# A change to a kernel

A Trainium2 kernel in raw Bass for eight cores. Each change is traced through the code before it is run; then its result is given, and at the end why.

## The inputs

The reference program's inputs, by name, type and shape, before any split over the cores:

~~~text
L0_attn_x: float32 [4, 2048, 256]
L0_attn_mask: bool [512, 512]
L0_attn_Wq: float32 [256, 256]
L0_attn_bq: float32 [256]
L0_attn_Wk: float32 [256, 256]
L0_attn_bk: float32 [256]
L0_attn_Wv: float32 [256, 256]
L0_attn_bv: float32 [256]
L0_attn_Wo: float32 [256, 256]
L0_attn_bo: float32 [256]
L0_ffn_w_gate: float32 [704, 256]
L0_ffn_w_up: float32 [704, 256]
L0_ffn_w_down: float32 [256, 704]
L0_c: float32 [4, 256]
L0_wmod: float32 [256, 1536]
~~~

## The kernel

This version passes the check below. Parts that the changes do not touch are left out, as marked.

~~~python
from contextlib import ExitStack
import concourse.bass as bass
from concourse import mybir
ALU = mybir.AluOpType
ACT = mybir.ActivationFunctionType
F32 = mybir.dt.float32
F32R = mybir.dt.float32r
AX_X = mybir.AxisListType.X
CORES = 8
P = 128
D = 256
COLUMNS = 17
DC = D // P
HEADS, DH = 16, 16
HPC = HEADS // DC
RG = 4
RW = P // RG
SETS = HEADS // RG
VE = DH + 1
FF = 704
FC = (FF + P - 1) // P
FL = FF - (FC - 1) * P
BLK = 16
SEQ = 2048
PAST = SEQ // 2 // P
OWN = SEQ // 2 // P
TILES = PAST + OWN
GT = 4
GW = GT * P
GROUPS = TILES // GT
LN_EPS = 1e-5
ATT_EPS = 1e-6
SIX = 1.0 / 6.0
TINY = 1e-12
ROUND_K = float(2 ** 22 - 4)
ROUND_C = float(2 ** 22 + 4)
TIE = 1.0 + 2.0 ** -22
HALF = FF // 2
UNITS = FC + 2 * DC
FFN_SLOT = TILES
FFN_LEAD = 4
GAIN_SLOT = 5
LAST_SLOT = FFN_SLOT + OWN + 3
SCALE_IN, DIVIDE_IN, ROUND_IN, FINISH_IN = ({k + lag: [k] for k in range(FC)} for lag in range(-1, 3))
# ... lines 45 to 47 left out
ABS_IN = dict(ROUND_IN)
WEIGHT_JOBS_IN = {4: [("gu", 0, 0, 0)], 5: [("gu", 0, 1, 0), ("gu", 0, 0, 1)], 6: [("gu", 0, 1, 1)], 7: [("gu", 1, 0, 0)],
                  8: [("gu", 1, 1, 0)], 9: [("gu", 1, 0, 1), ("gu", 1, 1, 1)], 11: [("wd", 0)], 13: [("wd", 1)], 14: [("wd", 2)]}
STATS_IN, NORM_IN = {0: 2, 1: 3}, {3: 2, 6: 3}
WARM_UP = 18
WEIGHT_JOBS = [job for s in sorted(WEIGHT_JOBS_IN) for job in WEIGHT_JOBS_IN[s]]
GU_JOBS = sum(job[0] == "gu" for job in WEIGHT_JOBS)
WD_JOBS = len(WEIGHT_JOBS) - GU_JOBS
def blocks(ap):
    return ap.rearrange("p (n b) -> p n b", b=BLK)
def per_block(ap, n):
    return ap.unsqueeze(2).broadcast_to([ap.shape[0], n, BLK])
def is_own(t):
    return PAST <= t < TILES
NO_JOBS = [[], [], [], []]
def front_jobs(s):
    g = s // GT + 1
    if g >= GROUPS:
        return None, NO_JOBS
    jobs = [[], [], ["xT0", "xT1"], []], [["q0"], [], ["q1", "k0"], ["k1"]], [["v0"], [], ["v1", "kt0"], ["kt1"]]
    return g, {1: jobs[0], 2: jobs[1] if g * GT >= PAST else NO_JOBS, 3: jobs[2] if g * GT >= PAST else NO_JOBS}.get(s % GT, NO_JOBS)
def work_banks():
    bank, turn = {}, 0
# ... lines 71 to 89 left out
def adaln_block(nc, x_first, x_own, columns, kv_bias, rows_in, wqkvT, woT_in, w_gate, w_up, w_down, wmod, out):
    x_tiles = (x_first.rearrange("(s p) d -> p s d", p=P), x_own.rearrange("(s p) d -> p s d", p=P))
    out_tiles = out.rearrange("(s p) d -> p s d", p=P)
    JOBS, BANK = work_banks()
    with ExitStack() as ctx:
        prep = ExitStack()
        def sb(name, shape, dtype=F32, stack=ctx):
            return stack.enter_context(nc.sbuf_tensor(name, shape, dtype))
        def sem(name):
            return ctx.enter_context(nc.semaphore(name))
        X = sb("X", [P, OWN, D])
# ... lines 101 to 104 left out
        ident = sb("ident", [P, P])
# ... lines 106 to 114 left out
        mod_f = sb("mod_f", [P, 4])
        causal = sb("causal", [P, P])
        minus_one = sb("minus_one", [P, 1])
        bnst, mv = sb("bnst", [P, GT, 6]), sb("mv", [P, GROUPS, GT, 2])
        var_eps, rstd, nmr = (sb(n, [P, GROUPS, GT]) for n in ("var_eps", "rstd", "nmr"))
        xn = sb("xn", [P, GT, D])
        hT = sb("hT", [P, 2, DC, GW])
        hqTH, hqTL = (sb(n, [P, 2, FC, P], F32R) for n in ("hqTH", "hqTL"))
        ex = sb("ex", [P, 2, GW])
        ek = sb("ek", [P, 2, D])
        phiT = sb("phiT", [P, 2, 4, GW])
        q_one = sb("q_one", [P, 2, DC, 2, P])
        ktok = sb("ktok", [P, 2, GT, D])
        vext = sb("vext", [P, 2, GT, HEADS, VE])
        sT = sb("sT", [P, 2, HEADS, P])
        state = sb("state", [P, 2, SETS, RG, RW])
        numT_sb = sb("numT_sb", [P, SETS, P])
        den, rden = sb("den", [P, HEADS]), sb("rden", [P, HEADS])
        merged = sb("merged", [P, 2, D])
        mergedT = sb("mergedT", [P, 2, DC, P])
        bnst1, mv1 = sb("bnst1", [P, 2, 6]), sb("mv1", [P, 2, 2])
        var_eps1 = sb("var_eps1", [P, 2])
        x_past = phiT[:].rearrange("p a c n -> p (a c n)")[:, 0:PAST * D].rearrange("p (t d) -> p t d", d=D)
        raw_gu = sb("raw_gu", [P, 2 * FC, D], stack=prep)
        raw_d = sb("raw_d", [P, DC, FF], stack=prep)
        wmod_sb = sb("wmod_sb", [P, DC, 6 * D], stack=prep)
        wo_raw = sb("wo_raw", [P, DC, D], stack=prep)
        siluT = sb("siluT", [P, DC], stack=prep)
        silu_rep = sb("silu_rep", [P, DC, P], stack=prep)
        brow = sb("brow", [2, 2 * D], stack=prep)
        ones, onesR = sb("ones", [2, P], stack=prep), sb("onesR", [2, P], F32R, prep)
# ... lines 146 to 155 left out
        NX, NH = D // BLK, FF // BLK
        FA = FC // 2
# ... lines 158 to 164 left out
        banks = ctx.enter_context(nc.psum_tensor("banks", [P, 8, 512], F32))
        score = banks[:, 0:4].rearrange("p b (h n) -> p b h n", n=P)
        numT = banks[:, 4, :].rearrange("p (j n) -> p j n", j=SETS)
        numer = banks[:, 4, :].rearrange("p (h e) -> p h e", e=RW)
        state_sum = banks[:, 5, 0:HEADS * VE].rearrange("p (c h e) -> p c h e", c=DC, e=VE)
        gu_ps = [banks[:, 3 * p:3 * p + 3].rearrange("p b n -> p (b n)") for p in range(2)]
        xT_ps = [banks[:, 3 * p, 0:D].rearrange("p (c n) -> p c n", c=DC) for p in range(2)]
        hTb_ps = [banks[:, 3 * p + 1, 0:(FC - FA) * P] for p in range(2)]
        hTa_ps, y_ps = banks[:, 6, 0:FA * P], banks[:, 7, 0:D]
        ha_ps = [gu_ps[p][:, 1024 - FA * P:1024 - FA * P + FF] for p in range(2)]
        in_x = [sem(f"in_x{g}") for g in range(GROUPS)]
        in_small, in_bias, in_rows, in_kv, in_q, in_wo, in_d = (
            sem(n) for n in ("in_small", "in_bias", "in_rows", "in_kv", "in_q", "in_wo", "in_d"))
        in_gu = [sem("in_gate"), sem("in_up")]
        in_mod = [sem(f"in_mod{j}") for j in range(2)]
        names = """consts zeroed silu_ready bqk_ready onecol_ready mod_full mod_ready kvb_ready
            kvbH_ready kvb_step kvb_parts_ready gain_full gain_step gain_ready rows_full rows_ready gabo_step gabo_ready
            wo_ready absmax_ready scale_ready nsc_ready rcp_ready v_ready a_ready s_ready q_ready wq_ready
            weights_full weightsH_ready guL_ready wdL_ready""".split()
        W = {n: sem("w_" + n) for n in names}
        names = """bn_ready stats_ready ve_ready rstd_ready nmr_ready xn_ready xT_ready hT_ready
            kvproj_ready vpast_ready kpast_ready qk_ready negative_ready exp_ready phi_ready q_one_ready
            v_full vext_ready kt_ready ktok_ready score_ready maskA_ready copyB_ready maskB_ready
            padded numT_ready numTsb_ready numer_ready den_ready rden_ready merged_ready kv_ready state_ready mT_ready mergedT_ready y_ready xg_ready
            x1_ready bn1_ready mv1_ready var1_ready rstd1_ready nmr1_ready""".split()
        S = {n: sem("att_" + n) for n in names}
        names = """xn xc h2 xmax xsc xnsc xr xv xa xs xqn xq xT xTH xTL gu sg h hmax hsc hnsc hr hv ha hs hqn hq hTa hTb
            hqTHa hqTHb hqTLa hqTLb y out pad""".split()
        F = {n: sem("f_" + n + "_ready") for n in names}
        stored = sem("stored")
        def after(engine, semaphore, count):
            if count > 0:
                engine.wait_ge(semaphore, count)
        units = [raw_gu[:, 2 * u:2 * u + 2, :].rearrange("p j d -> p (j d)") for u in range(FC)]
        units += [raw_d[:, r, HALF * n:HALF * n + HALF] for n in range(2) for r in range(DC)]
        width = [u.shape[1] for u in units]
        def weight_parts(job):
            if job[0] == "wd":
                k = 2 * job[1]
                if k + 2 < FC:
                    return "wd", [(P, 0, k), (P, D, k + 1)]
                return "wd", [(P, 0, k), (FL, D, k + 1)]
            _, m, kc, part = job
            w = 512 if part == 0 else FF - 512
            return "gu", (kc, m * FF + 512 * part, w)
        def last_of_part(n):
            return max([m + 1 for m in range(n) if WEIGHT_JOBS[m][3] == WEIGHT_JOBS[n][3]], default=0)
        def phi_of(t):
            return phiT[:, (t // GT) % 2, :, (t % GT) * P:(t % GT + 1) * P]
        def work(*job):
            return banks[:, BANK[job], :]
        def x_of(t):
            return X[:, t - PAST, :] if t >= PAST else x_past[:, t, :]
        QK = ("q0", "q1", "k0", "k1")
        def pieces(T):
            return ((0, FA * P), (FA * P, FF)) if T in (0, OWN - 1) else ((0, FF),)
        def made(T, piece=None):
            if T < 0:
                return 0
            return sum(len(pieces(t)) for t in range(T)) + (len(pieces(T)) if piece is None else piece + 1)
        block = ctx.enter_context(nc.Block())
        @block.sync
        def _(sp):
            def load_x(g):
                half, at = divmod(GT * g, PAST)
                target = (x_past, X)[half]
                sp.dma_start(target[:, at:at + GT, :], x_tiles[half][:, at:at + GT, :]).then_inc(in_x[g], 16)
            def load_gu(m, w):
                sp.dma_start(raw_gu[:, FC * m:FC * m + FC - 1, :],
                             w[0:(FC - 1) * P, :].rearrange("(j p) d -> p j d", p=P)).then_inc(in_gu[m], 16)
                sp.dma_start(raw_gu[0:FL, FC * m + FC - 1, :], w[(FC - 1) * P:FF, :]).then_inc(in_gu[m], 16)
# ... lines 236 to 248 left out
            for T in range(OWN):
                sp.wait_ge(F["out"], T + 1)
                sp.dma_start(out_tiles[:, T, :], X[:, T, :]).then_inc(stored, 16)
            sp.wait_ge(stored, 16 * OWN)
        @block.gpsimd
        def _(pool):
            def constants():
                for m in range(2):
                    nc.gpsimd.memset(raw_gu[FL:P, FC * m + FC - 1, :], 0.0).then_inc(W["zeroed"], 1)
                pool.wait_ge(W["zeroed"], 2)
                nc.gpsimd.memset(ident[:], 0.0).then_inc(W["consts"], 1)
                nc.gpsimd.memset(causal[:], 1.0).then_inc(W["consts"], 1)
                nc.gpsimd.memset(mhalf[:], -0.5).then_inc(W["consts"], 1)
                nc.gpsimd.memset(ones[:], 1.0).then_inc(W["consts"], 1)
                nc.gpsimd.memset(minus_one[:], -1.0).then_inc(W["consts"], 1)
                nc.gpsimd.memset(state[:].rearrange("p a j r e -> p (a j r e)"), 0.0).then_inc(S["padded"], 1)
                pool.wait_ge(W["consts"], 5)
                nc.gpsimd.affine_select(out=ident[:], in_=ident[:], compare_op=ALU.not_equal, fill=1.0,
                                        base=0, pattern=[[-1, P]], channel_multiplier=1).then_inc(W["consts"], 1)
                nc.gpsimd.affine_select(out=causal[:], in_=causal[:], compare_op=ALU.is_ge, fill=0.0,
                                        base=0, pattern=[[1, P]], channel_multiplier=-1).then_inc(W["consts"], 1)
            def front_rstd(g):
                pool.wait_ge(S["ve_ready"], g + 1)
                nc.gpsimd.tensor_tensor(rstd[:, g], var_eps[:, g], mhalf[:], ALU.pow).then_inc(S["rstd_ready"], 1)
            def fp4_divide(k):
                n = width[k] // BLK
                pool.wait_ge(W["rcp_ready"], k + 1)
                after(pool, W["q_ready"], k - 1)
                nc.gpsimd.tensor_tensor(blocks(qv[:, k % 2, 0:width[k]]), blocks(units[k]),
                                        per_block(rcp[:, k, 0:n], n), ALU.mult).then_inc(W["v_ready"], 1)
            def fp4_scale(k):
                n = width[k] // BLK
                pool.wait_ge(W["absmax_ready"], k + 1)
                nc.gpsimd.tensor_scalar(nsc[:, k, 0:n], amax[:, k, 0:n], -SIX, -TINY, ALU.mult, ALU.min).then_inc(W["nsc_ready"], 1)
                if k >= FC:
                    r = (k - FC) % DC
# ... lines 285 to 292 left out
            def weights_low(job):
                n = WEIGHT_JOBS.index(job)
                kc, lo, w = weight_parts(job)[1]
                pool.wait_ge(W["weightsH_ready"], n + 1)
                nc.gpsimd.tensor_tensor(guL[:, kc, lo:lo + w], gu_whole[:, lo % FF:lo % FF + w], guH[:, kc, lo:lo + w],
                                        ALU.subtract).then_inc(W["guL_ready"], 1)
            def output_weights():
                pool.wait_ge(in_wo, 16)
                pool.wait_ge(in_rows, 16)
                pool.wait_ge(W["gabo_step"], 3)
                nc.gpsimd.tensor_tensor(woT[:], wo_raw[:], ga_row[:].unsqueeze(1).broadcast_to([P, DC, D]),
                                        ALU.mult).then_inc(W["wo_ready"], 1)
                nc.gpsimd.tensor_tensor(gabo[:], bo_row, ga_row[:], ALU.mult).then_inc(W["gabo_ready"], 1)
            def attention(s):
                if is_own(s):
                    u = s - PAST
                    b = sT[:, u % 2, HPC:HEADS]
                    pool.wait_ge(S["copyB_ready"], u + 1)
                    nc.gpsimd.affine_select(out=b, in_=b, compare_op=ALU.is_ge, fill=0.0, base=0,
                                            pattern=[[0, HPC], [1, P]], channel_multiplier=-1).then_inc(S["maskB_ready"], 1)
                if is_own(s - 3) and (s - 3) % 2:
                    n, two = (s - 3 - PAST) // 2 + 1, slice(s - 4 - PAST, s - 2 - PAST)
                    pool.wait_ge(S["var1_ready"], n)
                    nc.gpsimd.tensor_tensor(rstd1[:, two], var_eps1[:], mhalf[:, 0:2], ALU.pow).then_inc(S["rstd1_ready"], 1)
            def feed_forward(T):
                def there(ahead):
                    return 0 <= T + ahead < OWN
                if there(2):
                    x, t = T % 2, (T + 2) % 4
                    nc.gpsimd.tensor_scalar(xnsc[:, t, :], xmax[:, t, :], -SIX, -TINY, ALU.mult, ALU.min).then_inc(F["xnsc"], 1)
                    pool.wait_ge(F["xqn"], T + 3)
                    after(pool, F["xT"], T + 1)
# ... lines 325 to 333 left out
                if there(-1):
                    p, t = (T - 1) % 2, (T - 1) % 4
                    if T == 1:
                        nc.gpsimd.memset(ha[:, :, FF:FC * P], 0.0).then_inc(F["pad"], 1)
                    nc.gpsimd.tensor_scalar(hnsc[:, t, :], hmax[:, t, :], -SIX, -TINY, ALU.mult, ALU.min).then_inc(F["hnsc"], 1)
                    pool.wait_ge(F["hnsc"], T)
                    for n, (lo, hi) in enumerate(pieces(T - 1)):
# ... lines 341 to 344 left out
                if there(4):
                    x = T % 2
                    pool.wait_ge(F["xn"], T + 5)
                    nc.gpsimd.tensor_tensor(xc[:, x, :], f_xn[:, x, :], cb_row[:], ALU.mult).then_inc(F["xc"], 1)
                    pool.wait_ge(F["xc"], T + 5)
                    nc.gpsimd.tensor_tensor(h2[:, T % 4, :], xc[:, x, :], sb_row[:], ALU.add).then_inc(F["h2"], 1)
                if there(0):
                    for n, (lo, hi) in enumerate(pieces(T)):
# ... lines 353 to 360 left out
            for s in range(-1, LAST_SLOT):
# ... lines 362 to 374 left out
                if is_own(s - 1):
                    pool.wait_ge(S["xn_ready"], (s - 1) // GT * GT + GT)
                    pool.wait_ge(W["gabo_ready"], 1)
                    nc.gpsimd.tensor_tensor(x_of(s - 1), x_of(s - 1), gabo[:], ALU.add).then_inc(S["xg_ready"], 1)
                if s >= FFN_SLOT - FFN_LEAD:
                    if s == FFN_SLOT - FFN_LEAD:
# ... lines 381 to 387 left out
        def _(act):
            def loads():
                act.dma_start(small[:], columns).then_inc(in_small, 16)
                act.dma_start(brow[:], kv_bias).then_inc(in_bias, 16)
            def condition():
                act.wait_ge(in_small, 16)
                nc.scalar.activation(siluT[:], cT, ACT.Silu).then_inc(W["silu_ready"], 1)
                nc.scalar.activation(silu_rep[:], cT.unsqueeze(2).broadcast_to([P, DC, P]), ACT.Silu).then_inc(W["silu_ready"], 1)
            def biases_high():
                act.wait_ge(W["kvb_ready"], 1)
                act.wait_ge(W["consts"], 5)
                nc.scalar.activation(kvbH[:], brow[:], ACT.Copy)
                nc.scalar.activation(onesR[:], ones[:], ACT.Copy).then_inc(W["kvbH_ready"], 1)
            def rows(n):
                act.wait_ge(W["rows_full"], n + 1)
                b = work("rows", n)
                if n == 0:
                    nc.scalar.activation(ga_row[:], b[:, 0:D], ACT.Copy)
                    nc.scalar.activation(sb_row[:], b[:, D:2 * D], ACT.Copy).then_inc(W["rows_ready"], 1)
                else:
                    nc.scalar.activation(cb_row[:], b[:, 0:D], ACT.Copy, bias=1.0).then_inc(W["rows_ready"], 1)
            def fp4_abs(k):
                act.wait_ge(W["v_ready"], k + 1)
                after(act, W["wq_ready"], k - 1)
                nc.scalar.activation(qa[:, k % 2, 0:width[k]], qv[:, k % 2, 0:width[k]], ACT.Abs,
                                     scale=ROUND_K).then_inc(W["a_ready"], 1)
# ... lines 414 to 427 left out
            def norm(g):
                act.wait_ge(S["nmr_ready"], g)
                act.wait_ge(in_x[g], 16)
                after(act, S["xT_ready"], 2 * g)
                for k in range(GT):
                    nc.scalar.activation(xn[:, k, :], x_of(GT * g + k), ACT.Identity, scale=rstd[:, g, k:k + 1],
                                         bias=nmr[:, g, k:k + 1]).then_inc(S["xn_ready"], 1)
            def modulate(g, ch):
                act.wait_ge(S["xT_ready"], 2 * g + ch + 1)
                if g == 0:
                    act.wait_ge(W["mod_ready"], 1)
                if g >= 2:
                    act.wait_ge(S["kvproj_ready"], GT * (g - 1))
                nc.scalar.activation(hT[:, g % 2, ch, :], work("front", g, f"xT{ch}"), ACT.Identity,
                                     scale=mod_f[:, 2 + ch:3 + ch], bias=mod_f[:, ch:ch + 1]).then_inc(S["hT_ready"], 1)
            def past_values(t):
                par, k = (t // GT) % 2, t % GT
                b = work("kv", t)
                act.wait_ge(S["kvproj_ready"], t + 1)
                after(act, S["kpast_ready"], t - 1)
                nc.scalar.activation(ek[:, t % 2, :], b[:, 0:D], ACT.Exp, bias=minus_one[:, 0:1])
                nc.scalar.activation(vext[:, par, k, :, 0:DH], b[:, D:2 * D].rearrange("p (h e) -> p h e", e=DH), ACT.Identity,
                                     scale=flag).then_inc(S["vpast_ready"], 1)
            def negative(g, j):
                n = 4 * (g - PAST // GT)
                act.wait_ge(S["qk_ready"], n + j + 1)
                if n + j == 0:
                    act.wait_ge(W["bqk_ready"], 1)
                after(act, S["phi_ready"], n - 1 + j)
                nc.scalar.activation(ex[:, j % 2, :], work("front", g, QK[j]), ACT.Relu,
                                     scale=-1.0, bias=bqkn[:, j:j + 1]).then_inc(S["negative_ready"], 1)
            def exponential(g, j):
                act.wait_ge(S["negative_ready"], 4 * (g - PAST // GT) + j + 1)
                nc.scalar.activation(ex[:, j % 2, :], ex[:, j % 2, :], ACT.Exp, scale=-1.0).then_inc(S["exp_ready"], 1)
            def queries_by_parity(t):
                u = t - PAST
                act.wait_ge(S["phi_ready"], 4 * (u // GT) + 4)
                after(act, S["score_ready"], u - 1)
                for e in range(2):
                    last = nc.scalar.activation(q_one[:, u % 2, :, e, :], phi_of(t)[:, 0:2, :], ACT.Identity, scale=parity[:, e:e + 1])
                last.then_inc(S["q_one_ready"], 1)
            def keys(g, j):
                act.wait_ge(S["kt_ready"], 2 * (g - PAST // GT) + j + 1)
                nc.scalar.activation(ktok[:, g % 2, 2 * j:2 * j + 2, :],
                                     work("front", g, f"kt{j}").rearrange("p (t d) -> p t d", t=2),
                                     ACT.Copy).then_inc(S["ktok_ready"], 1)
            def attention(s):
# ... lines 475 to 484 left out
                if is_own(s):
                    u = s - PAST
                    act.wait_ge(S["score_ready"], u + 1)
                    nc.scalar.activation(sT[:, u % 2, HPC:HEADS].rearrange("p h n -> p (h n)"),
                                         banks[:, 2:4].rearrange("p b n -> p (b n)"), ACT.Copy).then_inc(S["copyB_ready"], 1)
                if "q0" in jobs:
                    exponential(g, 0)
                if is_own(s - 2):
                    u = s - 2 - PAST
                    act.wait_ge(S["mT_ready"], u + 1)
                    nc.scalar.activation(mergedT[:, u % 2].rearrange("p c n -> p (c n)"), work("mT", s - 2)[:, 0:D],
                                         ACT.Copy).then_inc(S["mergedT_ready"], 1)
                if is_own(s - 1):
                    u = s - 1 - PAST
                    act.wait_ge(S["numT_ready"], u + 1)
                    after(act, S["numer_ready"], u)
                    nc.scalar.activation(numT_sb[:], numT, ACT.Copy).then_inc(S["numTsb_ready"], 1)
                if "xT0" in jobs:
                    modulate(g, 0)
# ... lines 504 to 512 left out
                def there(ahead):
                    return 0 <= T + ahead < OWN
# ... lines 515 to 567 left out
        def _(pe):
            emptied = [None] * 8
            def take(bank, until):
                if emptied[bank] is not None:
                    pe.wait_ge(*emptied[bank])
                emptied[bank] = until
                return banks[:, bank, :]
            def mod_columns(b, chunks):
                for n, j in enumerate(chunks):
                    for kc in range(DC):
                        last = nc.tensor.matmul(b[:, n:n + 1], wmod_sb[:, kc, j * P:(j + 1) * P], siluT[:, kc:kc + 1],
                                                start=(kc == 0), stop=(kc == DC - 1))
                return last
# ... lines 581 to 619 left out
            def past_projection(t):
# ... lines 621 to 629 left out
                if t == 0:
                    pe.wait_ge(W["kvb_parts_ready"], 1)
                nc.tensor.matmul(b, onesR[:], kvb_parts[:], start=False, stop=True).then_inc(S["kvproj_ready"], 1)
            def front(g, job):
                bank, o = BANK[("front", g, job)], g - PAST // GT
                if job in ("xT0", "xT1"):
                    ch = int(job[2])
                    b = take(bank, (S["hT_ready"], 2 * g + (ch + 1 if g else DC)))
                    if g == 0:
                        pe.wait_ge(W["consts"], 7)
                    for k in range(GT):
                        pe.wait_ge(S["xn_ready"], GT * g + k + 1)
                        last = nc.tensor.transpose(b[:, k * P:(k + 1) * P], xn[:, k, ch * P:(ch + 1) * P], ident[:])
                    last.then_inc(S["xT_ready"], 1)
                elif job in QK:
                    j = QK.index(job)
                    b = take(bank, (S["phi_ready"], 4 * o + j + 1))
                    if j == 0:
                        pe.wait_ge(S["hT_ready"], 2 * g + 2)
                        pe.wait_ge(in_q, 16)
                    for kc in range(DC):
                        last = nc.tensor.matmul(b, wqkv[:, kc, j * P:(j + 1) * P], hT[:, g % 2, kc, :],
                                                start=(kc == 0), stop=(kc == DC - 1))
                    last.then_inc(S["qk_ready"], 1)
                elif job in ("v0", "v1"):
                    j = int(job[1])
                    b = take(bank, (S["vext_ready"], 2 * o + j + 1))
                    for k in range(2):
                        tok = slice((2 * j + k) * P, (2 * j + k + 1) * P)
                        for kc in range(DC):
                            last = nc.tensor.matmul(b[:, k * D:(k + 1) * D], hT[:, g % 2, kc, tok], wqkv[:, kc, 2 * D:3 * D],
                                                    start=(kc == 0), stop=(kc == DC - 1))
                    last.then_inc(S["v_full"], 1)
                else:
                    j = int(job[2])
                    b = take(bank, (S["ktok_ready"], 2 * o + j + 1))
                    pe.wait_ge(S["phi_ready"], 4 * o + 4)
                    for k in range(2):
                        for ch in range(DC):
                            last = nc.tensor.transpose(b[:, k * D + ch * P:k * D + (ch + 1) * P],
                                                       phiT[:, g % 2, 2 + ch, (2 * j + k) * P:(2 * j + k + 1) * P], ident[:])
                    last.then_inc(S["kt_ready"], 1)
            def scores(t):
                for ch in range(DC):
                    for r in range(RG):
                        rows = slice(32 * r, 32 * r + 32)
                        last = nc.tensor.matmul(score[:, r, 2 * ch:2 * ch + 2, :].rearrange("p h n -> p (h n)"),
                                                phi_of(t)[rows, 2 + ch, :], q_one[rows, (t - PAST) % 2, ch].rearrange("p e n -> p (e n)"))
                last.then_inc(S["score_ready"], 1)
            def numerators(t):
                u, par, k = t - PAST, (t // GT) % 2, t % GT
                pe.wait_ge(S["state_ready"], u + 1)
                if k == 0:
                    pe.wait_ge(S["vext_ready"], 2 * (u // GT) + 2)
                after(pe, S["merged_ready"], u)
                for j in range(SETS):
                    nc.tensor.matmul(numT[:, j, :], state[:, u % 2, j].rearrange("p r e -> p (r e)"),
                                     phiT[:, par, j * RG // HPC, k * P:(k + 1) * P],
                                     start=(j == 0), stop=False, skip_group_check=True)
                pe.wait_ge(S["maskA_ready"], u + 1)
                for at in range(HEADS):
                    if at == HPC:
                        pe.wait_ge(S["maskB_ready"], u + 1)
                    head = HPC * (at // 2 % 2) + 2 * (at // 4) + at % 2
                    j, r = divmod(head, RG)
                    last = nc.tensor.matmul(numT[RW * r:RW * r + VE, j, :], vext[:, par, k, head, :], sT[:, u % 2, at, :],
                                            start=False, stop=(at == HEADS - 1), skip_group_check=True)
                last.then_inc(S["numT_ready"], 1)
            def numerators_by_token(t):
                u = t - PAST
                b = banks[:, 4, :]
                pe.wait_ge(S["numTsb_ready"], u + 1)
                for j in range(SETS):
                    last = nc.tensor.transpose(b[:, j * P:(j + 1) * P], numT_sb[:, j, :], ident[:])
                last.then_inc(S["numer_ready"], 1)
            def add_state(t):
                par, k = (t // GT) % 2, t % GT
                if t < PAST:
                    pe.wait_ge(S["kpast_ready"], t + 1)
                    if t == 0:
                        pe.wait_ge(W["onecol_ready"], 1)
                elif k == 0:
                    pe.wait_ge(S["vext_ready"], 2 * (t // GT - PAST // GT) + 2)
                    pe.wait_ge(S["ktok_ready"], 2 * (t // GT - PAST // GT) + 2)
                for ch in range(DC):
                    last = nc.tensor.matmul(state_sum[:, ch].rearrange("p h e -> p (h e)"), ktok[:, par, k, ch * P:(ch + 1) * P],
                                            vext[:, par, k, HPC * ch:HPC * (ch + 1), :].rearrange("p h e -> p (h e)"),
                                            start=(t == 0 and ch == 0), stop=(t == TILES - 2 and ch == DC - 1), skip_group_check=True)
                last.then_inc(S["kv_ready"], 1)
            def attention(s):
                g, jobs = front_jobs(s)
                own = is_own(s)
                if own:
                    u = s - PAST
                    for bank in (0, 1):
                        take(bank, (S["maskA_ready"], u + 1))
                    for bank in (2, 3):
                        take(bank, (S["copyB_ready"], u + 1))
                    pe.wait_ge(S["q_one_ready"], u + 1)
                    scores(s)
# ... lines 730 to 733 left out
                if is_own(s - 2):
                    u2 = s - 2 - PAST
                    b = take(BANK[("mT", s - 2)], (S["mergedT_ready"], u2 + 1))
                    pe.wait_ge(S["merged_ready"], u2 + 1)
                    for ch in range(DC):
                        last = nc.tensor.transpose(b[:, ch * P:(ch + 1) * P], merged[:, u2 % 2, ch * P:(ch + 1) * P], ident[:])
                    last.then_inc(S["mT_ready"], 1)
                if is_own(s - 1):
                    numerators(s - 1)
# ... lines 743 to 746 left out
                if is_own(s - 2):
                    b = take(BANK[("y", s - 2)], (S["x1_ready"], u2 + 1))
                    pe.wait_ge(S["mergedT_ready"], u2 + 1)
                    if u2 == 0:
                        pe.wait_ge(W["wo_ready"], 1)
                    for ch in range(DC):
                        last = nc.tensor.matmul(b[:, 0:D], mergedT[:, u2 % 2, ch, :], woT[:, ch, :],
                                                start=(ch == 0), stop=(ch == DC - 1))
                    last.then_inc(S["y_ready"], 1)
                if is_own(s - 1):
                    numerators_by_token(s - 1)
                for job in jobs[3]:
                    front(g, job)
            def feed_forward(T):
                def there(ahead):
                    return 0 <= T + ahead < OWN
# ... lines 763 to 804 left out
                if there(-1):
                    p = (T - 1) % 2
                    if T == 1:
                        pe.wait_ge(F["pad"], 1)
                    pe.wait_ge(F["hq"], made(T - 1, 0))
                    after(pe, F["hqTLb"], T - 1)
                    if T == 1:
                        take(6, None)
                    for f in range(FA):
                        last = nc.tensor.transpose(hTa_ps[:, f * P:(f + 1) * P], ha[:, p, f * P:(f + 1) * P], ident[:])
                    last.then_inc(F["hTa"], 1)
                    pe.wait_ge(F["hq"], made(T - 1))
                    for f in range(FA, FC):
                        last = nc.tensor.transpose(hTb_ps[p][:, (f - FA) * P:(f - FA + 1) * P], ha[:, p, f * P:(f + 1) * P], ident[:])
                    last.then_inc(F["hTb"], 1)
            pe.wait_ge(W["consts"], 7)
            for _ in range(WARM_UP):
                nc.tensor.matmul(banks[:, 7, 0:P], ident[:], causal[:], start=True, stop=True)
            for job in JOBS[-1]:
                if job[0] == "front":
                    front(0, job[2])
                else:
                    start_job(job)
            for s in range(0, LAST_SLOT):
                attention(s)
                for job in JOBS.get(s, []):
                    if job[0] in ("gain", "rows"):
                        start_job(job)
                    if job[0] == "weights":
                        weight_job(job)
                if s == TILES:
                    emptied[4], emptied[5] = (S["merged_ready"], OWN), (S["state_ready"], OWN)
                if s >= FFN_SLOT - FFN_LEAD:
                    feed_forward(s - FFN_SLOT)
        @block.vector
        def _(dve):
            def modulation():
                b = work("mod")
                dve.wait_ge(W["mod_full"], 1)
                nc.vector.tensor_copy(mod_f[:, 0:2], b[:, 0:2])
                nc.vector.tensor_scalar(mod_f[:, 2:4], b[:, 2:4], 1.0, None, ALU.add).then_inc(W["mod_ready"], 1)
            def biases():
                dve.wait_ge(in_bias, 16)
                nc.vector.tensor_scalar(brow[:, 0:D], brow[:, 0:D], 1.0, None, ALU.add).then_inc(W["kvb_ready"], 1)
                dve.wait_ge(in_small, 16)
                nc.vector.tensor_scalar(bqk1[:], bqk, 1.0, None, ALU.add)
                nc.vector.tensor_scalar(bqkn[:], bqk, -1.0, None, ALU.mult).then_inc(W["bqk_ready"], 1)
                nc.vector.tensor_copy(vext[:, :, :, :, DH:VE].rearrange("p a t h e -> p (a t) (h e)"),
                                      flag.unsqueeze(1).broadcast_to([P, 2 * GT, HEADS])).then_inc(W["onecol_ready"], 1)
            def biases_low():
                dve.wait_ge(W["kvbH_ready"], 1)
                dve.wait_ge(W["consts"], 7)
                nc.vector.tensor_tensor(kvb_rest[:], brow[:], kvbH[:], ALU.subtract).then_inc(W["kvb_step"], 1)
                dve.wait_ge(W["kvb_step"], 1)
                nc.vector.tensor_scalar(brow[:], kvbH[:], ident[0:2, 0:1], None, ALU.mult).then_inc(W["kvb_step"], 1)
                dve.wait_ge(W["kvb_step"], 2)
                nc.vector.scalar_tensor_tensor(out=kvb_parts[:], in0=kvb_rest[:], scalar=ident[0:2, 1:2], in1=brow[:],
                                               op0=ALU.mult, op1=ALU.add).then_inc(W["kvb_parts_ready"], 1)
            def guarded(g, w, step, done, first):
                nc.vector.tensor_scalar(gsign[:, 0:w], g, 0.0, 2.0, ALU.is_ge, ALU.mult)
                nc.vector.tensor_scalar(gabs[:, 0:w], g, -1.0, 0.25, ALU.mult, ALU.max).then_inc(step, 1)
                dve.wait_ge(step, first + 1)
                nc.vector.tensor_tensor(gabs[:, 0:w], gabs[:, 0:w], g, ALU.max).then_inc(step, 1)
                dve.wait_ge(step, first + 2)
                nc.vector.scalar_tensor_tensor(out=g, in0=gsign[:, 0:w], scalar=-1.0, in1=gabs[:, 0:w],
                                               op0=ALU.add, op1=ALU.mult).then_inc(done, 1)
            def gain_columns():
                dve.wait_ge(W["gain_full"], 1)
                nc.vector.tensor_copy(gains[:], work("gain")[:, 0:DC]).then_inc(W["gain_step"], 1)
                dve.wait_ge(W["gain_step"], 1)
                guarded(gains[:], DC, W["gain_step"], W["gain_ready"], 1)
            def gain_row():
                dve.wait_ge(W["rows_ready"], 1)
                dve.wait_ge(W["gain_ready"], 1)
                guarded(ga_row[:], D, W["gabo_step"], W["gabo_step"], 0)
            def fp4_scales(k):
# ... lines 881 to 886 left out
                nc.vector.tensor_reduce(amax[:, k, 0:n], blocks(units[k]), axis=AX_X, op=ALU.max,
                                        apply_absolute_value=True).then_inc(W["absmax_ready"], 1)
                dve.wait_ge(W["absmax_ready"], k + 1)
                nc.vector.tensor_scalar(sclr[:, k, 0:n], amax[:, k, 0:n], SIX * TIE, TINY, ALU.mult, ALU.max).then_inc(W["scale_ready"], 1)
                dve.wait_ge(W["scale_ready"], k + 1)
                nc.vector.reciprocal(rcp[:, k, 0:n], sclr[:, k, 0:n]).then_inc(W["rcp_ready"], 1)
            def fp4_round(k):
                w = width[k]
                dve.wait_ge(W["a_ready"], k + 1)
                after(dve, W["q_ready"], k)
                nc.vector.scalar_tensor_tensor(out=qs[:, 0:w], in0=qa[:, k % 2, 0:w], scalar=ROUND_C,
                                               in1=qv[:, k % 2, 0:w], op0=ALU.max, op1=ALU.add).then_inc(W["s_ready"], 1)
                dve.wait_ge(W["s_ready"], k + 1)
                nc.vector.scalar_tensor_tensor(out=qa[:, k % 2, 0:w], in0=qa[:, k % 2, 0:w], scalar=ROUND_C,
                                               in1=qs[:, 0:w], op0=ALU.max, op1=ALU.subtract).then_inc(W["q_ready"], 1)
            def weights_low(job):
                n = WEIGHT_JOBS.index(job)
                b = work("weights", *job)
                dve.wait_ge(W["weightsH_ready"], n + 1)
                for rows, col, k in weight_parts(job)[1]:
                    last = nc.vector.tensor_tensor(wdL[0:rows, k, :], b[0:rows, col:col + D], wdH[0:rows, k, :], ALU.subtract)
                last.then_inc(W["wdL_ready"], 1)
            def stats(g):
                dve.wait_ge(in_x[g], 16)
                after(dve, S["stats_ready"], g)
                for k in range(GT):
                    nc.vector.bn_stats(bnst[:, k, :], x_of(GT * g + k)).then_inc(S["bn_ready"], 1)
                dve.wait_ge(S["bn_ready"], 4 * g + 4)
                for k in range(GT):
                    last = nc.vector.bn_aggr(mv[:, g, k, :], bnst[:, k, :])
                last.then_inc(S["stats_ready"], 1)
                dve.wait_ge(S["stats_ready"], g + 1)
                nc.vector.tensor_scalar(var_eps[:, g], mv[:, g, :, 1], LN_EPS, None, ALU.add).then_inc(S["ve_ready"], 1)
            def norm_shift(g):
                dve.wait_ge(S["rstd_ready"], g + 1)
                nc.vector.scalar_tensor_tensor(out=nmr[:, g], in0=mv[:, g, :, 0], scalar=-1.0, in1=rstd[:, g],
                                               op0=ALU.mult, op1=ALU.mult).then_inc(S["nmr_ready"], 1)
            def first_norm():
                dve.wait_ge(S["rstd_ready"], 1)
                for k in range(GT):
                    nc.vector.tensor_scalar(xn[:, k, :], x_of(k), mv[:, 0, k, 0:1], rstd[:, 0, k:k + 1], ALU.subtract,
                                            ALU.mult).then_inc(S["xn_ready"], 1)
            def first_modulate():
                dve.wait_ge(S["xT_ready"], 2)
                dve.wait_ge(W["mod_ready"], 1)
                nc.vector.tensor_scalar(hT[:, 0, 1, :], work("front", 0, "xT1"), mod_f[:, 3:4], mod_f[:, 1:2], ALU.mult,
                                        ALU.add).then_inc(S["hT_ready"], 1)
            def past_keys(t):
                par, k = (t // GT) % 2, t % GT
                dve.wait_ge(S["vpast_ready"], t + 1)
                nc.vector.scalar_tensor_tensor(out=ktok[:, par, k, :], in0=work("kv", t)[:, 0:D], scalar=1.0,
                                               in1=ek[:, t % 2, :], op0=ALU.max, op1=ALU.min).then_inc(S["kpast_ready"], 1)
            def phi(g, j):
                n = 4 * (g - PAST // GT) + j + 1
                dve.wait_ge(S["exp_ready"], n)
                if n == 1:
                    dve.wait_ge(S["xn_ready"], PAST)
                nc.vector.scalar_tensor_tensor(out=phiT[:, g % 2, j, :], in0=work("front", g, QK[j]),
                                               scalar=bqk1[:, j:j + 1], in1=ex[:, j % 2, :],
                                               op0=ALU.add, op1=ALU.max).then_inc(S["phi_ready"], 1)
            def values(g, j):
                dve.wait_ge(S["v_full"], 2 * (g - PAST // GT) + j + 1)
                if j == 0:
                    dve.wait_ge(S["kv_ready"], GT * (g - 1))
                    dve.wait_ge(in_rows, 16)
                b = work("front", g, f"v{j}")
                two = vext[:, g % 2, 2 * j:2 * j + 2]
                nc.vector.memset(two[:, :, :, DH:VE], 1.0)
                for k in range(2):
                    last = nc.vector.tensor_tensor(two[:, k, :, 0:DH], b[:, k * D:(k + 1) * D].rearrange("p (h e) -> p h e", e=DH),
                                                   bv_row.rearrange("p (h e) -> p h e", e=DH), ALU.add)
                last.then_inc(S["vext_ready"], 1)
            def attention(s):
                g, jobs = front_jobs(s)
                jobs = sum(jobs, [])
                if is_own(s):
                    u = s - PAST
                    dve.wait_ge(S["score_ready"], u + 1)
                    nc.vector.tensor_tensor(sT[:, u % 2, 0:HPC], banks[:, 0:2].rearrange("p b (h n) -> p (b h) n", n=P),
                                            causal[:].unsqueeze(1).broadcast_to([P, HPC, P]), ALU.mult).then_inc(S["maskA_ready"], 1)
                if s < PAST:
                    past_keys(s)
                if "q0" in jobs:
                    phi(g, 0)
                if "v0" in jobs:
                    values(g, 0)
                if "q1" in jobs:
                    phi(g, 1)
                    phi(g, 2)
                if "v1" in jobs:
                    values(g, 1)
                if is_own(s):
                    u = s - PAST
                    dve.wait_ge(S["kv_ready"], s)
                    if u == 0:
                        dve.wait_ge(S["padded"], 1)
                    of_chunk = state[:, u % 2].rearrange("p (c j) r e -> p c (j r) e", c=DC)
                    for ch in range(DC):
                        last = nc.vector.tensor_tensor(of_chunk[:, ch, :, 0:VE], state_sum[:, ch],
                                                       headmask.unsqueeze(2).broadcast_to([P, HPC, VE]), ALU.mult)
                    last.then_inc(S["state_ready"], 1)
                if is_own(s - 2):
                    u, t = s - 2 - PAST, s - 2
                    dve.wait_ge(S["y_ready"], u + 1)
                    dve.wait_ge(S["xg_ready"], u + 1)
                    nc.vector.tensor_tensor(x_of(t), work("y", t)[:, 0:D], x_of(t), ALU.add).then_inc(S["x1_ready"], 1)
                if is_own(s - 1):
                    o = s - 1 - PAST
                    dve.wait_ge(S["numer_ready"], o + 1)
                    nc.vector.tensor_scalar(den[:], numer[:, :, DH], ATT_EPS, None, ALU.add).then_inc(S["den_ready"], 1)
                    dve.wait_ge(S["den_ready"], o + 1)
                    nc.vector.reciprocal(rden[:], den[:]).then_inc(S["rden_ready"], 1)
                    dve.wait_ge(S["rden_ready"], o + 1)
                    nc.vector.tensor_tensor(merged[:, o % 2, :].rearrange("p (h e) -> p h e", e=DH), numer[:, :, 0:DH],
                                            rden[:].unsqueeze(2).broadcast_to([P, HEADS, DH]), ALU.mult).then_inc(S["merged_ready"], 1)
                if "k1" in jobs:
                    phi(g, 3)
# ... lines 1004 to 1019 left out
            def feed_forward(T):
                def there(ahead):
                    return 0 <= T + ahead < OWN
# ... lines 1023 to 1039 left out
                if there(3):
                    dve.wait_ge(F["h2"], T + 4)
                    nc.vector.tensor_reduce(xmax[:, u, :], blocks(h2[:, u, :]), axis=AX_X, op=ALU.max,
                                            apply_absolute_value=True).then_inc(F["xmax"], 1)
                if there(2):
                    dve.wait_ge(F["xs"], T + 3)
# ... lines 1046 to 1066 left out
                if there(0):
                    t = T % 4
                    for n, (lo, hi) in enumerate(pieces(T)):
# ... lines 1070 to 1078 left out
                        nc.vector.tensor_reduce(hmax[:, t, of_blocks], blocks(h[:, T % 2, lo:hi]), axis=AX_X, op=ALU.max,
                                                apply_absolute_value=True).then_inc(F["hmax"], 1)
                        dve.wait_ge(F["hmax"], m)
                        nc.vector.tensor_scalar(hsc[:, t, of_blocks], hmax[:, t, of_blocks], SIX * TIE, TINY, ALU.mult,
# ... lines 1083 to 1089 left out
            def fp4_steps(s):
                for k in ROUND_IN.get(s, []):
                    fp4_round(k)
                for k in SCALE_IN.get(s, []):
                    fp4_scales(k)
# ... lines 1095 to 1125 left out
def kernel(**inputs):
# ... lines 1127 to 1143 left out
    for core in range(CORES):
# ... lines 1145 to 1149 left out
    arg = {n: nc.dram_tensor(n, a.shape, mybir.dt.from_np(a.dtype), kind="ExternalInput").ap() for n, a in maps[0].items()}
    out = nc.dram_tensor("out", (half, x.shape[2]), F32, kind="ExternalOutput").ap()
# ... lines 1152 to 1156 left out
~~~

## The check

Each version is built for the chip and then run in the instruction-level simulator with its race detector on. The run must end, and the outputs must be finite and agree with the reference within bounds. A version can fail by a data race, a semaphore race, a deadlock, NaN or inf, wrong values, a read of memory that it has not written, or a refusal by the build. The simulator fills memory that was never written with NaN and refuses most reads of bytes that still belong to an earlier tile.

## Change 1, to the kernel above

~~~diff
--- before.py
+++ after.py
@@ -127,7 +127,7 @@
         ktok = sb("ktok", [P, 2, GT, D])
         vext = sb("vext", [P, 2, GT, HEADS, VE])
         sT = sb("sT", [P, 2, HEADS, P])
-        state = sb("state", [P, 2, SETS, RG, RW])
+        state = sb("state", [P, 2, DC, HPC, VE])
         numT_sb = sb("numT_sb", [P, SETS, P])
         den, rden = sb("den", [P, HEADS]), sb("rden", [P, HEADS])
         merged = sb("merged", [P, 2, D])
@@ -185,7 +185,7 @@
         names = """bn_ready stats_ready ve_ready rstd_ready nmr_ready xn_ready xT_ready hT_ready
             kvproj_ready vpast_ready kpast_ready qk_ready negative_ready exp_ready phi_ready q_one_ready
             v_full vext_ready kt_ready ktok_ready score_ready maskA_ready copyB_ready maskB_ready
-            padded numT_ready numTsb_ready numer_ready den_ready rden_ready merged_ready kv_ready state_ready mT_ready mergedT_ready y_ready xg_ready
+            numT_ready numTsb_ready numer_ready den_ready rden_ready merged_ready kv_ready state_ready mT_ready mergedT_ready y_ready xg_ready
             x1_ready bn1_ready mv1_ready var1_ready rstd1_ready nmr1_ready""".split()
         S = {n: sem("att_" + n) for n in names}
         names = """xn xc h2 xmax xsc xnsc xr xv xa xs xqn xq xT xTH xTL gu sg h hmax hsc hnsc hr hv ha hs hqn hq hTa hTb
@@ -261,7 +261,6 @@
                 nc.gpsimd.memset(mhalf[:], -0.5).then_inc(W["consts"], 1)
                 nc.gpsimd.memset(ones[:], 1.0).then_inc(W["consts"], 1)
                 nc.gpsimd.memset(minus_one[:], -1.0).then_inc(W["consts"], 1)
-                nc.gpsimd.memset(state[:].rearrange("p a j r e -> p (a j r e)"), 0.0).then_inc(S["padded"], 1)
                 pool.wait_ge(W["consts"], 5)
                 nc.gpsimd.affine_select(out=ident[:], in_=ident[:], compare_op=ALU.not_equal, fill=1.0,
                                         base=0, pattern=[[-1, P]], channel_multiplier=1).then_inc(W["consts"], 1)
@@ -678,14 +677,9 @@
                 last.then_inc(S["score_ready"], 1)
             def numerators(t):
                 u, par, k = t - PAST, (t // GT) % 2, t % GT
-                pe.wait_ge(S["state_ready"], u + 1)
                 if k == 0:
                     pe.wait_ge(S["vext_ready"], 2 * (u // GT) + 2)
                 after(pe, S["merged_ready"], u)
-                for j in range(SETS):
-                    nc.tensor.matmul(numT[:, j, :], state[:, u % 2, j].rearrange("p r e -> p (r e)"),
-                                     phiT[:, par, j * RG // HPC, k * P:(k + 1) * P],
-                                     start=(j == 0), stop=False, skip_group_check=True)
                 pe.wait_ge(S["maskA_ready"], u + 1)
                 for at in range(HEADS):
                     if at == HPC:
@@ -693,14 +687,20 @@
                     head = HPC * (at // 2 % 2) + 2 * (at // 4) + at % 2
                     j, r = divmod(head, RG)
                     last = nc.tensor.matmul(numT[RW * r:RW * r + VE, j, :], vext[:, par, k, head, :], sT[:, u % 2, at, :],
-                                            start=False, stop=(at == HEADS - 1), skip_group_check=True)
+                                            start=True, stop=True)
                 last.then_inc(S["numT_ready"], 1)
             def numerators_by_token(t):
                 u = t - PAST
                 b = banks[:, 4, :]
                 pe.wait_ge(S["numTsb_ready"], u + 1)
                 for j in range(SETS):
-                    last = nc.tensor.transpose(b[:, j * P:(j + 1) * P], numT_sb[:, j, :], ident[:])
+                    nc.tensor.matmul(b[:, j * P:(j + 1) * P], numT_sb[:, j, :], ident[:], is_transpose=True,
+                                     start=(j == 0), stop=False, skip_group_check=True)
+                pe.wait_ge(S["state_ready"], u + 1)
+                for ch in range(DC):
+                    last = nc.tensor.matmul(numer[:, HPC * ch:HPC * (ch + 1), 0:VE], phi_of(t)[:, ch, :],
+                                            state[:, u % 2, ch].rearrange("p h e -> p (h e)"),
+                                            start=False, stop=(ch == DC - 1), skip_group_check=True)
                 last.then_inc(S["numer_ready"], 1)
             def add_state(t):
                 par, k = (t // GT) % 2, t % GT
@@ -818,8 +818,8 @@
                         last = nc.tensor.transpose(hTb_ps[p][:, (f - FA) * P:(f - FA + 1) * P], ha[:, p, f * P:(f + 1) * P], ident[:])
                     last.then_inc(F["hTb"], 1)
             pe.wait_ge(W["consts"], 7)
-            for _ in range(WARM_UP):
-                nc.tensor.matmul(banks[:, 7, 0:P], ident[:], causal[:], start=True, stop=True)
+            for n in range(WARM_UP):
+                nc.tensor.matmul(numT[:, n % SETS, :], ident[:], causal[:], start=True, stop=True)
             for job in JOBS[-1]:
                 if job[0] == "front":
                     front(0, job[2])
@@ -978,11 +978,8 @@
                 if is_own(s):
                     u = s - PAST
                     dve.wait_ge(S["kv_ready"], s)
-                    if u == 0:
-                        dve.wait_ge(S["padded"], 1)
-                    of_chunk = state[:, u % 2].rearrange("p (c j) r e -> p c (j r) e", c=DC)
                     for ch in range(DC):
-                        last = nc.vector.tensor_tensor(of_chunk[:, ch, :, 0:VE], state_sum[:, ch],
+                        last = nc.vector.tensor_tensor(state[:, u % 2, ch], state_sum[:, ch],
                                                        headmask.unsqueeze(2).broadcast_to([P, HPC, VE]), ALU.mult)
                     last.then_inc(S["state_ready"], 1)
                 if is_own(s - 2):
~~~

### Trace

1. The diff, in order.
 - `state` goes from [P, 2, SETS, RG, RW] to [P, 2, DC, HPC, VE].
 - Semaphore `padded`, its Pool memset of `state` and its DVE wait go.
 - `numerators` loses `wait_ge(S["state_ready"], u + 1)` and the four state matmuls. The head matmuls into bank 4 become `start=True, stop=True`.
 - `numerators_by_token` writes its transposes as matmuls with `is_transpose=True`, then waits for `state_ready` and adds two state matmuls into `numer`.
 - The warm-up moves from bank 7 to bank 4.
 - The DVE writes `state[:, u % 2, ch]` directly.

2. Are all bytes of the new `state` written? Per buffer there are 2·8·17 = 272 floats. The DVE writes `state[:, u % 2, ch]`, shape [128, 8, 17], for ch 0 and 1, so all 272 are covered. Space falls from 4096 to 2176 bytes per partition. The removed memset has no remaining reader of its padding, and its only wait, on `padded`, is removed too. The other `consts` counts (5, then 7) never included it.

3. Do the head matmuls clear each other? For head 5, j=1 and r=1, so the output is partitions 32 to 48, columns 128 to 255. `start=True` clears bits of bank 4 in quadrant 1, but not data (the Trainium skill, PSUM page). Each (j, r) block gets exactly one matmul, so nothing needs the cleared bits. All sixteen blocks survive.

4. Rows 32r+17 to 32r+31 are no longer written by `numerators`, yet ACT copies all of `numT`. Is this NaN? The warm-up runs n = 0..17 over `n % SETS`, writing all 128 partitions of all four column blocks from `ident` and `causal`, after `wait_ge(W["consts"], 7)`. At u=1 the padding rows hold token-major results of u=0, all written by full-height transposes. After the transpose, padding lands in e = 17..31. The DVE reads only `numer[:, :, DH]` and `[:, :, 0:DH]`, i.e. e ≤ 16. The padding is harmless.

5. Does the state add land on the transposed data? Transpose j=0 has `start=True`, which clears bank 4's bits in all quadrants, overwrites columns 0..127 and sets their bits; the PSUM page says an fp32 transpose does set them. For j=1..3 the bits are clear, so they overwrite and set. The state matmuls with `start=False` then add. Column j·128+32r+e is head 4j+r, e; `numer[:, 8ch:8ch+8, 0:17]` is heads 8ch on. `phi_of(t)[:, ch, :]` is [128 features, 128 tokens] and the moving operand has 136 columns, so the result is token by (head, e), as wanted. The output pattern is 8 runs of 17, 136 elements, within bank 4. The element counts agree; the Trainium skill does not say how the builder compares a 3-D output with a 2-D operand, so no fault is claimed.

6. Are later reads of `state` and `phiT` safe? `state(u+2)` reuses the buffer after `kv_ready` at s+2, a count that includes tile t+1, where t is the tile of `state(u)`. `phiT` of the same parity is rewritten only after `qk_ready` from projections in a later slot than the transposes, e.g. slot 14 at the earliest for a group two ahead. PE matmuls finish in program order, so the tile's token-major pass is over. For t=8 these hazards are far away.

7. What else did the removed `state_ready` wait order? The DVE reads `state_sum`, bank 5, at slot s after `dve.wait_ge(S["kv_ready"], s)`. `add_state(s)` then adds the next tile to that same bank. `add_state` has waits for `kpast_ready`, `vext_ready` and `ktok_ready`, but none for `state_ready`. In the passing code the only printed PE wait on it during attention was at the head of `numerators`.

8. Where is `add_state` called? The call is in omitted lines of PE `attention`. The first read, for tile 8, needs exactly tiles 0..7. The call for tile 8 must therefore come after `numerators(8)`, in slot 9, if the old wait protected it. The omitted stretch immediately after `numerators(s - 1)` precedes the y matmul and `numerators_by_token(s - 1)`. The DVE's slot-s demand for `kv_ready >= s` fits a call `add_state(s - 1)` there. A call delayed to slot 10 would still be protected; the printed text does not exclude that or a wait at the call, so this placement stays an inference.

9. Middle trip with that placement, s=12, adding tile 11. Before it, `after(pe, S["merged_ready"], u)` with u=3 waits for three merges. The third, tile 10, is issued by the DVE in slot 11 after the state read of tile 11. The VectorE queue is strict FIFO, so by the third merge's increment that read is over. Bank 5 is ordered here, and likewise at the last trip: s=15 adds tile 14, with six merges awaited.

10. First trip, s=9, adding tile 8, u=0. `after(pe, S["merged_ready"], 0)` emits nothing, and `is_own(7)` is false, so no mT wait. Among the remaining waits:
 - `maskA_ready >= 1`, incremented in DVE slot 8 before the state read.
 - `maskB_ready >= 1`, from Pool after ACT's copy.
 - `q_one_ready >= 2`, from ACT, fed by `phi_ready` 4 and `score_ready`.
 - In `add_state(8)`, k=0: `vext_ready >= 2` and `ktok_ready >= 2`, from group 2, whose jobs run in slots 5 to 7.
 None follows the DVE's read of `state_sum` for tile 8. That read became ready with `kv_ready` = 8, after which the PE ran on freely.

11. The consequence: matmuls of tile 8 write bank 5 while the DVE may still read its sum for tile 8. The new `pe.wait_ge(S["state_ready"], 1)` sits later, in `numerators_by_token(8)`, and cannot order what the PE already issued. It is both an unordered read and write and a bank 5 conflict.

12. Can the moved wait deadlock? The DVE state step for tile 8 needs `kv_ready` 8, already given in slot 8 under this placement; it waits for nothing of `numerators_by_token(8)`. No cycle appears.

13. Weighing: arithmetic, bits, padding and space hold. The forecast fault is the lost order between the first own tile's DVE read of bank 5 and `add_state(8)`, existing only for u=0, since later tiles are covered through `merged_ready`. It rests on the inferred call position. A data race is the likeliest first report; a pass remains possible if the call or its wait lies elsewhere.

Verdict before the run: it fails with a data race (chance of passing: 32 in 100).

### Result

The version failed with a data race.

~~~text
PsumBankConflict: PSUM bank conflict (core 0): PE WRITE(banks) and the earlier DVE READ(banks) both use PSUM bank 5, partitions 0-31, and nothing orders them: the earlier instruction is DVE instruction #119 and engine PE is only synchronized with DVE instructions through #117.
Prior Instruction I-2235 : DVE TensorTensor out=[dt.float32@state_set+136:[[544, 128], [1, 136]]] in=[dt.float32@banks_set+2696:[[4096, 128], [1, 136]], dt.float32@small_set+3:[[17, 128], [1, 8], [0, 17]]] op=AluOpType.mult  update:S[att_state_ready]++1
Current Instruction I-1164 :  PE Matmult wait:S[att_ktok_ready]>=2 out=[dt.float32@banks_set+2560:[[4096, 128], [1, 136]]] in=[dt.float32@vext_set:[[2176, 128], [1, 136]], dt.float32@ktok_set:[[2048, 128], [1, 128]]] start_tensor_calc=False stop_tensor_calc=False tile_size=(128, 128) tile_position=(0, 0) 
~~~

## Trying a fix

Steps 7, 10 and 11 found this fault. DVE #119 reads `state_sum` for chunk 1 into `state_set+136`. PE I-1164 is chunk 0 of `add_state(8)`, writing bank 5 at offset 2560, with DVE known only through #117. `add_state` must itself await `state_ready`.

~~~diff
--- before.py
+++ after.py
@@ -712,4 +712,5 @@
                     pe.wait_ge(S["vext_ready"], 2 * (t // GT - PAST // GT) + 2)
                     pe.wait_ge(S["ktok_ready"], 2 * (t // GT - PAST // GT) + 2)
+                after(pe, S["state_ready"], t - PAST + 1)
                 for ch in range(DC):
                     last = nc.tensor.matmul(state_sum[:, ch].rearrange("p h e -> p (h e)"), ktok[:, par, k, ch * P:(ch + 1) * P],
~~~

For tile t the wait is for t - 7 state reads, so both DVE reads of bank 5 precede the write; past tiles emit no wait. Read t itself waits for `kv_ready` at t, from tiles before t, and nothing ahead of it on the DVE queue waits for `add_state(t)` or later PE work, so no cycle appears. No space or semaphore is added. The remaining risk is a hidden fault in the new bank 4 accumulation, whose transposes and state matmuls share one group, or in the padding rows. The message came before that pass ran. Chance of passing: 86 in 100.

The patched version passed the check.

The pass confirms that the added wait orders the bank 5 write in the simulator; the patched version was not run on a chip. The patch cures the fault. That the head matmuls of a tile still run ahead of this wait rests on the `add_state` call coming after `numerators`, which is in left-out lines. The patch gives up the freedom of `add_state` to run before the state read of its tile, which correctness forbids anyway. The try is too strict in "must itself await": a wait on `state_ready` for the same count earlier on the PE queue, but behind `add_state` of the tile before, would also serve, as the old one in `numerators` did.

## Why change 1 failed

A write to a PSUM bank must be ordered, directly or through other waits, after another engine's earlier read of the same bank and quadrant. In the passing kernel, `pe.wait_ge(S["state_ready"], u + 1)` at the head of `numerators` gave this order for bank 5, ahead of the `add_state` call (which is in left-out lines).

A chip would have the same gap. The PSUM page says that a TensorE write meeting a VectorE read in one bank and quadrant raises `PSUM_COLLISION` and mostly gives the reader wrong data; if the write came wholly before the read, the sum would already include tile 8. Neither was run on a chip.

The trace in hindsight. The forecast was right, with the right cause. Steps 7 and 10 decided it: the lost `state_ready` wait, and no substitute at u=0.

Step 6 is false in "slot 14 at the earliest for a group two ahead": at s=14, g = 14 // 4 + 1 = 4 = `GROUPS`, so `front_jobs` gives no jobs and no later group rewrites that parity.

Step 10 is false in "fed by `phi_ready` 4 and `score_ready`": for u=1, `after(act, S["score_ready"], u - 1)` has count 0 and emits nothing. Neither error touches the finding.

Step 8 guessed the call's place from left-out lines, and steps 9 to 12 used it. The message settles that `add_state(8)` is unordered with the read. The patched version's pass settles the operand-shape doubt of step 5 for the build and simulator only.

To carry over. When a wait moves to a later point on an engine's queue, list every instruction between the old and new place that relied on it, including other users of the same PSUM bank. Test the first trip separately where a substitute wait such as `after(..., u)` has count 0.
